# A change to a kernel

A Trainium2 kernel in raw Bass. Each change is traced through the code before it is run; then its result is given, and at the end why.

## The inputs

From the reference program:

~~~python
kernel_name = 'mk_dlrm_tower_d1_rec_r8_a581c6'
~~~

The reference program's inputs, by name, type and shape:

~~~text
r_dense_features: float32 [2048, 128]
ids: int32 [2048, 26]
tbl_0: float32 [1250, 128]
tbl_1: float32 [125000, 128]
tbl_2: float32 [12500, 128]
tbl_3: float32 [1250, 128]
tbl_4: float32 [1000, 128]
tbl_5: float32 [1250, 128]
tbl_6: float32 [1250, 128]
tbl_7: float32 [12500, 128]
tbl_8: float32 [1250, 128]
tbl_9: float32 [1000, 128]
tbl_10: float32 [1250, 128]
tbl_11: float32 [1000, 128]
tbl_12: float32 [1000, 128]
tbl_13: float32 [12500, 128]
tbl_14: float32 [1000, 128]
tbl_15: float32 [1250, 128]
tbl_16: float32 [1250, 128]
tbl_17: float32 [12500, 128]
tbl_18: float32 [12500, 128]
tbl_19: float32 [1250, 128]
tbl_20: float32 [1000, 128]
tbl_21: float32 [1000, 128]
tbl_22: float32 [1250, 128]
tbl_23: float32 [12500, 128]
tbl_24: float32 [12500, 128]
tbl_25: float32 [1000, 128]
W_top1: float32 [607, 512]
b_top1: float32 [512]
W_top2: float32 [512, 256]
b_top2: float32 [256]
W_top3: float32 [256, 1]
~~~

## The kernel

This version passes the check below.

~~~python
from contextlib import ExitStack
import concourse.bass as bass
from concourse import mybir
BATCH, FIELDS, DIM = 2048, 26, 128
VECTORS = FIELDS + 1
PAIRS = VECTORS * (VECTORS - 1) // 2
DELTAS = VECTORS // 2
PAD = 32
TILE = 128
TILES = 2
CHUNK = TILES * TILE
CHUNKS = BATCH // CHUNK
QUADS = 4
GROUPS = TILE // QUADS
CHUNK_GROUPS = CHUNK // QUADS
FIELDS_PER_BANK = 4
BATCHES = -(-VECTORS // FIELDS_PER_BANK)
GROUPS_PER_BANK = 4
GROUPS_PER_STEP = 2 * GROUPS_PER_BANK
STEPS = GROUPS // GROUPS_PER_STEP
HIDDEN1, HIDDEN2 = 512, 256
PAIR_TILES = 3
PAIR_ROWS = PAIRS // PAIR_TILES
WHOLE = PAIR_ROWS // VECTORS
REST = PAIR_ROWS - WHOLE * VECTORS
KTILES = PAIR_TILES + 1
MTILES1, MTILES2 = HIDDEN1 // 128, HIDDEN2 // 128
WRAP = VECTORS + DELTAS
def batch_fields(b):
    return range(b * FIELDS_PER_BANK, min((b + 1) * FIELDS_PER_BANK, VECTORS))
def pair_runs():
    for k in range(PAIR_TILES):
        for w in range(WHOLE):
            yield k, w * VECTORS, k * WHOLE + w + 1, 0, VECTORS
        yield k, WHOLE * VECTORS, DELTAS, k * REST, REST
def build(nc, dense, ids, tables, w1, b1, w2, b2, w3, out):
    fp32, int32 = mybir.dt.float32, mybir.dt.int32
    ALU, ACT = mybir.AluOpType, mybir.ActivationFunctionType
    scratch = nc.dram_tensor("scratch", (128, WRAP, CHUNK_GROUPS), fp32, kind="Internal").ap()
    w1_pairs = w1[0:PAIRS, :].rearrange("(k p) n -> p k n", p=PAIR_ROWS)
    with ExitStack() as ctx:
        def sb(name, shape, dt=fp32):
            return ctx.enter_context(nc.sbuf_tensor(name, shape, dt))
        def ps(name, shape):
            return ctx.enter_context(nc.psum_tensor(name, shape, fp32))
        def sem(name):
            return ctx.enter_context(nc.semaphore(name))
        identity = sb("identity", [128, 128])
        index = [sb(f"index{t}", [TILE, FIELDS], int32) for t in range(TILES)]
        rows = [sb(f"rows{t}", [TILE, VECTORS, DIM]) for t in range(TILES)]
        vectors = [sb(f"vectors{t}", [DIM, TILE, PAD]) for t in range(TILES)]
        products = sb("products", [128, VECTORS, CHUNK_GROUPS])
        features = sb("features", [128, KTILES, CHUNK])
        w1_sb = sb("w1_sb", [128, KTILES, HIDDEN1])
        w1_again = sb("w1_again", [128, HIDDEN1])
        w2_sb = sb("w2_sb", [128, MTILES1, HIDDEN2])
        w3_sb = sb("w3_sb", [128, MTILES2])
        b1_sb = sb("b1_sb", [128, MTILES1])
        b2_sb = sb("b2_sb", [128, MTILES2])
        hidden1 = sb("hidden1", [128, MTILES1, CHUNK])
        hidden2 = sb("hidden2", [128, MTILES2, CHUNK])
        y_sb = sb("y_sb", [1, BATCH])
        transposed = ps("transposed", [128, 2, FIELDS_PER_BANK, TILE])
        gram = ps("gram", [128, 2, 2, 512])
        mlp = ps("mlp", [128, 2, 2, CHUNK])
        ids_loaded = [sem(f"ids_loaded{t}") for t in range(TILES)]
        dense_loaded = [sem(f"dense_loaded{t}") for t in range(TILES)]
        rows_loaded = [[sem(f"rows_loaded{t}_{b}") for b in range(BATCHES)] for t in range(TILES)]
        identity_made = sem("identity_made")
        pads_zeroed = sem("pads_zeroed")
        weights_loaded = sem("weights_loaded")
        weights_summed = sem("weights_summed")
        batch_transposed = sem("batch_transposed")
        batch_kept = sem("batch_kept")
        step_multiplied = sem("step_multiplied")
        step_kept = sem("step_kept")
        scratch_written = sem("scratch_written")
        pairs_loaded = sem("pairs_loaded")
        layer_multiplied = sem("layer_multiplied")
        layer_kept = sem("layer_kept")
        out_written = sem("out_written")
        TR = TILES * BATCHES
        GR = TILES * STEPS
        SCRATCH_DMAS = 2
        PAIR_DMAS = len(list(pair_runs()))
        WEIGHT_DMAS = 7
        LAYER = 4
        block = ctx.enter_context(nc.Block())
        @block.sync
        def _(sp):
            def load_tile(at, t):
                sp.dma_start(index[t][:, :], ids[bass.ds(at, TILE), :]).then_inc(ids_loaded[t], 16)
                sp.dma_start(rows[t][:, 0, :], dense[bass.ds(at, TILE), :]).then_inc(dense_loaded[t], 16)
            def reorder(chunk):
                sp.wait_ge(step_kept, chunk * GR + (2 + GR))
                sp.dma_start(scratch[:, 0:VECTORS, :], products[:, :, :]).then_inc(scratch_written, 16)
                sp.dma_start(scratch[:, VECTORS:WRAP, :], products[:, 0:WRAP - VECTORS, :])\
                    .then_inc(scratch_written, 16)
                sp.wait_ge(scratch_written, 16 * SCRATCH_DMAS + chunk * (16 * SCRATCH_DMAS))
                for k, row, delta, i, count in pair_runs():
                    pairs = bass.AP(scratch.tensor, i * WRAP * CHUNK_GROUPS + (i + delta) * CHUNK_GROUPS,
                                    [[(WRAP + 1) * CHUNK_GROUPS, count],
                                     [PAD * WRAP * CHUNK_GROUPS, QUADS], [1, CHUNK_GROUPS]])
                    into = features[row:row + count, k, :].rearrange("p (q g) -> p q g", q=QUADS)
                    sp.dma_start(into, pairs).then_inc(pairs_loaded, 16)
            for t in range(TILES):
                load_tile(t * TILE, t)
            with sp.Fori(0, CHUNKS - 1) as c:
                for t in range(TILES):
                    at = sp.snap(c * CHUNK + (CHUNK + t * TILE))
                    sp.wait_ge(batch_transposed, c * TR + (t + 1) * BATCHES)
                    load_tile(at, t)
                reorder(c)
            reorder(CHUNKS - 1)
            sp.wait_ge(layer_kept, LAYER * CHUNKS)
            sp.dma_start(out.rearrange("b o -> o b"), y_sb[:, :]).then_inc(out_written, 16)
            sp.wait_ge(out_written, 16)
        @block.gpsimd
        def _(pool):
            nc.gpsimd.memset(identity[:, :], 0.0).then_inc(identity_made, 1)
            pool.wait_ge(identity_made, 1)
            nc.gpsimd.affine_select(out=identity[:, :], in_=identity[:, :], compare_op=ALU.not_equal, fill=1.0,
                                    base=0, pattern=[[-1, 128]], channel_multiplier=1).then_inc(identity_made, 1)
            def gather(t, b):
                for v in batch_fields(b):
                    if v:
                        pool.indirect_dma_start(
                            rows[t][:, v, :], None, tables[v - 1][:, :],
                            bass.IndirectOffsetOnAxis(ap=index[t][:, v - 1:v], axis=0),
                        ).then_inc(rows_loaded[t][b], 16)
            for t in range(TILES):
                pool.wait_ge(ids_loaded[t], 16)
                for b in range(BATCHES):
                    gather(t, b)
            batches = pool.alloc_register("batches")
            pool.reg_mov(batches, 1)
            with pool.Fori(0, CHUNKS - 1) as c:
                for t in range(TILES):
                    for b in range(BATCHES):
                        count = pool.snap(batches)
                        if b == 0:
                            pool.wait_ge(ids_loaded[t], c * 16 + 32)
                        pool.wait_ge(batch_transposed, count)
                        pool.reg_add(batches, batches, 1)
                        gather(t, b)
        @block.tensor
        def _(pe):
            pe.wait_ge(identity_made, 2)
            pe.wait_ge(pads_zeroed, TILES)
            def transpose_batch(c, t, b):
                n = t * BATCHES + b
                fields = batch_fields(b)
                gathers = len(fields) - (b == 0)
                pe.wait_ge(rows_loaded[t][b], c * (16 * gathers) + 16 * gathers)
                if b == 0:
                    pe.wait_ge(dense_loaded[t], c * 16 + 16)
                pe.wait_ge(batch_kept, c * TR + (n + 1))
                for v in fields:
                    last = nc.tensor.transpose(transposed[:, n % 2, v % FIELDS_PER_BANK, :],
                                               rows[t][:, v, :], identity[:, :])
                last.then_inc(batch_transposed, 1)
            def multiply_step(c, t, s):
                n = t * STEPS + s
                if s == 0:
                    pe.wait_ge(batch_kept, c * TR + ((t + 1) * BATCHES + 2))
                pe.wait_ge(step_kept, c * GR + (n + 1))
                for g in range(GROUPS_PER_STEP):
                    at = (s * GROUPS_PER_STEP + g) * QUADS
                    bank, col = divmod(g, GROUPS_PER_BANK)
                    col *= QUADS * VECTORS
                    four = vectors[t][:, at:at + QUADS, :]
                    last = nc.tensor.matmul(gram[:, n % 2, bank, col:col + QUADS * VECTORS],
                                            four.rearrange("d s v -> d (s v)"), four[:, :, 0:VECTORS],
                                            start=True, stop=True)
                last.then_inc(step_multiplied, 1)
            def layers(c):
                pe.wait_ge(pairs_loaded, c * (16 * PAIR_DMAS) + 16 * PAIR_DMAS)
                for m in range(MTILES1):
                    for k in range(KTILES):
                        height = PAIR_ROWS if k < PAIR_TILES else DIM
                        last = nc.tensor.matmul(mlp[:, m // 2, m % 2, :],
                                                w1_sb[0:height, k, m * 128:(m + 1) * 128],
                                                features[0:height, k, :], start=(k == 0), stop=(k == KTILES - 1))
                    if m % 2:
                        last.then_inc(layer_multiplied, 1)
                pe.wait_ge(layer_kept, c * LAYER + 2)
                for m in range(MTILES2):
                    for k in range(MTILES1):
                        last = nc.tensor.matmul(mlp[:, 0, m, :], w2_sb[:, k, m * 128:(m + 1) * 128],
                                                hidden1[:, k, :], start=(k == 0), stop=(k == MTILES1 - 1))
                last.then_inc(layer_multiplied, 1)
                pe.wait_ge(layer_kept, c * LAYER + 3)
                for k in range(MTILES2):
                    last = nc.tensor.matmul(mlp[0:1, 1, 0, :], w3_sb[:, k:k + 1], hidden2[:, k, :],
                                            start=(k == 0), stop=(k == MTILES2 - 1))
                last.then_inc(layer_multiplied, 1)
            pe.wait_ge(weights_loaded, 16 * WEIGHT_DMAS)
            pe.wait_ge(weights_summed, 1)
            with pe.Fori(0, CHUNKS) as c:
                for t in range(TILES):
                    for b in range(BATCHES):
                        transpose_batch(c, t, b)
                    for s in range(STEPS):
                        multiply_step(c, t, s)
                layers(c)
        @block.vector
        def _(dve):
            for t in range(TILES):
                nc.vector.memset(vectors[t][:, :, VECTORS:PAD], 0.0).then_inc(pads_zeroed, 1)
            dve.sem_inc(batch_kept, 2)
            dve.wait_ge(weights_loaded, 16 * WEIGHT_DMAS)
            nc.vector.tensor_tensor(w1_sb[:, PAIR_TILES, :], w1_sb[:, PAIR_TILES, :], w1_again[:, :], ALU.add)\
                .then_inc(weights_summed, 1)
            with dve.Fori(0, CHUNKS) as c:
                for t in range(TILES):
                    for b in range(BATCHES):
                        n = t * BATCHES + b
                        fields = batch_fields(b)
                        dve.wait_ge(batch_transposed, c * TR + (n + 1))
                        if b == 0:
                            nc.vector.tensor_copy(
                                features[:, PAIR_TILES, :]
                                .rearrange("d (q t g) -> d t g q", q=QUADS, t=TILES)[:, t, :, :],
                                transposed[:, n % 2, 0, :].rearrange("d (g q) -> d g q", q=QUADS))
                        nc.vector.tensor_copy(
                            vectors[t][:, :, fields[0]:fields[-1] + 1].rearrange("d s v -> d v s"),
                            transposed[:, n % 2, 0:len(fields), :]).then_inc(batch_kept, 1)
        @block.scalar
        def _(act):
            act.sem_inc(step_kept, 2)
            for into, source in (
                (w1_sb[0:PAIR_ROWS, 0:PAIR_TILES, :], w1_pairs),
                (w1_sb[:, PAIR_TILES, :], w1[PAIRS:PAIRS + DIM, :]),
                (w1_again[:, :], w1[PAIRS + DIM:PAIRS + 2 * DIM, :]),
                (w2_sb[:, :, :], w2.rearrange("(k p) n -> p k n", p=128)),
                (w3_sb[:, :], w3),
                (b1_sb[:, :], b1),
                (b2_sb[:, :], b2),
            ):
                act.dma_start(into, source).then_inc(weights_loaded, 16)
            act.wait_ge(weights_loaded, 16 * WEIGHT_DMAS)
            with act.Fori(0, CHUNKS) as c:
                for t in range(TILES):
                    for s in range(STEPS):
                        n = t * STEPS + s
                        first = t * GROUPS + s * GROUPS_PER_STEP
                        act.wait_ge(step_multiplied, c * GR + (n + 1))
                        for q in range(QUADS):
                            part = slice(PAD * q, PAD * (q + 1))
                            block_q = gram[part, n % 2, :, 0:GROUPS_PER_BANK * QUADS * VECTORS]\
                                .rearrange("p b (g x) -> p b g x", g=GROUPS_PER_BANK)[:, :, :, q * VECTORS:(q + 1) * VECTORS]
                            into = products[part, :, first:first + GROUPS_PER_STEP]\
                                .rearrange("p j (b g) -> p b g j", b=2)
                            last = nc.scalar.activation(into, block_q, ACT.Copy)
                        last.then_inc(step_kept, 1)
                for half in range(2):
                    act.wait_ge(layer_multiplied, c * LAYER + (half + 1))
                    for m in range(2 * half, 2 * half + 2):
                        last = nc.scalar.activation(hidden1[:, m, :], mlp[:, half, m % 2, :], ACT.Relu,
                                                    bias=b1_sb[:, m:m + 1])
                    last.then_inc(layer_kept, 1)
                act.wait_ge(layer_multiplied, c * LAYER + 3)
                for m in range(MTILES2):
                    last = nc.scalar.activation(hidden2[:, m, :], mlp[:, 0, m, :], ACT.Relu, bias=b2_sb[:, m:m + 1])
                last.then_inc(layer_kept, 1)
                act.wait_ge(layer_multiplied, c * LAYER + 4)
                nc.scalar.activation(
                    y_sb[:, bass.ds(c * CHUNK, CHUNK)].rearrange("o (t g q) -> o q t g", t=TILES, q=QUADS),
                    mlp[0:1, 1, 0, :].rearrange("o (q t g) -> o q t g", q=QUADS, t=TILES),
                    ACT.Copy).then_inc(layer_kept, 1)
def _w1_order():
    at = {}
    for a in range(VECTORS):
        for b in range(a + 1, VECTORS):
            at[a, b] = DIM + len(at)
    order = []
    for _, _, delta, first, count in pair_runs():
        for i in range(first, first + count):
            j = (i + delta) % VECTORS
            order.append(at[min(i, j), max(i, j)])
    return order + list(range(DIM)) + list(range(DIM + PAIRS, DIM + PAIRS + DIM))
def kernel(**inputs):
    import numpy as _np
    import concourse.bacc as _bacc
    from concourse import mybir as _mybir
    from concourse.bass_utils import run_bass_kernel_spmd as _run
    nc = _bacc.Bacc("TRN2", target_bir_lowering=False, num_devices=1)
    arrays = {}
    def declare(name, a):
        arrays[f"in_{name}_dram"] = _np.ascontiguousarray(a)
        return nc.dram_tensor(f"in_{name}_dram", a.shape, _mybir.dt.from_np(a.dtype), kind="ExternalInput").ap()
    dense = declare("dense", inputs["r_dense_features"])
    ids = declare("ids", inputs["ids"])
    tables = [declare(f"tbl_{f}", inputs[f"tbl_{f}"]) for f in range(FIELDS)]
    w1 = declare("w1", _np.asarray(inputs["W_top1"])[_w1_order()])
    def columns(name):
        return declare(name, _np.asarray(inputs[name]).reshape(-1, 128).T)
    rest = [columns("b_top1"), declare("W_top2", inputs["W_top2"]), columns("b_top2"), columns("W_top3")]
    out = nc.dram_tensor("out_0_dram", (BATCH, 1), _mybir.dt.float32, kind="ExternalOutput").ap()
    build(nc, dense, ids, tables, w1, *rest, out)
    r = _run(nc, [arrays], core_ids=[0])
    return r.results[0]["out_0_dram"]
~~~

## The check

Each version is built for the chip and then run in the instruction-level simulator with its race detector on. The run must end, and the outputs must be finite and agree with the reference within bounds. A version can fail by a data race, a semaphore race, a deadlock, NaN or inf, wrong values, a read of memory that it has not written, or a refusal by the build. The simulator fills memory that was never written with NaN and refuses most reads of bytes that still belong to an earlier tile. The race detector takes semaphore waits and drains, with what follows from them, as order. Queue order serves between TensorE's matmuls and transposes, except in the row-tile case below; on another engine it does not order a compute instruction's write after an earlier compute instruction's read, whatever the distance. It also counts as data races, when nothing orders them, two engines on one PSUM bank and 32-partition quadrant, reads included; two matmuls from different row tiles of one tiling mode into one bank and quadrant; and two Pool instructions in which different Q7 cores both read or both write the same 16 partitions, the cores being counted from each operand's start partition. A wait on an engine's compute instruction covers its earlier compute instructions. Most reads of SBUF or PSUM bytes last written under another tensor's name are refused, padding included.

## Change 1, to the kernel above

~~~diff
--- before.py
+++ after.py
@@ -1,8 +1,17 @@
 from contextlib import ExitStack
 import concourse.bass as bass
 from concourse import mybir
-BATCH, FIELDS, DIM = 2048, 26, 128
+BATCH, DIM = 2048, 128
+ROWS = (1250, 125000, 12500, 1250, 1000, 1250, 1250, 12500, 1250, 1000, 1250, 1000, 1000, 12500, 1000, 1250,
+        1250, 12500, 12500, 1250, 1000, 1000, 1250, 12500, 12500, 1000)
+FIELDS = len(ROWS)
+SHORT = 1000
+GATHERED = [f for f in range(FIELDS) if ROWS[f] != SHORT]
+ONE_HOT = [f for f in range(FIELDS) if ROWS[f] == SHORT]
+PARTS = 8
+PART_ROWS = SHORT // PARTS
 VECTORS = FIELDS + 1
+TRANSPOSED = 1 + len(GATHERED)
 PAIRS = VECTORS * (VECTORS - 1) // 2
 DELTAS = VECTORS // 2
 PAD = 32
@@ -13,31 +22,33 @@
 QUADS = 4
 GROUPS = TILE // QUADS
 CHUNK_GROUPS = CHUNK // QUADS
-FIELDS_PER_BANK = 4
-BATCHES = -(-VECTORS // FIELDS_PER_BANK)
-GROUPS_PER_BANK = 4
-GROUPS_PER_STEP = 2 * GROUPS_PER_BANK
-STEPS = GROUPS // GROUPS_PER_STEP
+BANK = 512
+BATCH_VECTORS = BANK // TILE
+BATCHES = -(-TRANSPOSED // BATCH_VECTORS)
+HOT_FIELDS = BANK // CHUNK
+HOT_BATCHES = -(-len(ONE_HOT) // HOT_FIELDS)
+HOT_BUFFERS = 4
+BANK_GROUPS = 4
+STEP_GROUPS = 2 * BANK_GROUPS
+STEPS = GROUPS // STEP_GROUPS
+STEP_FIELDS = 2 * BANK // CHUNK
+INDEX_STEPS = len(ONE_HOT) // STEP_FIELDS
 HIDDEN1, HIDDEN2 = 512, 256
 PAIR_TILES = 3
 PAIR_ROWS = PAIRS // PAIR_TILES
-WHOLE = PAIR_ROWS // VECTORS
-REST = PAIR_ROWS - WHOLE * VECTORS
 KTILES = PAIR_TILES + 1
 MTILES1, MTILES2 = HIDDEN1 // 128, HIDDEN2 // 128
-WRAP = VECTORS + DELTAS
-def batch_fields(b):
-    return range(b * FIELDS_PER_BANK, min((b + 1) * FIELDS_PER_BANK, VECTORS))
-def pair_runs():
-    for k in range(PAIR_TILES):
-        for w in range(WHOLE):
-            yield k, w * VECTORS, k * WHOLE + w + 1, 0, VECTORS
-        yield k, WHOLE * VECTORS, DELTAS, k * REST, REST
+STAGES = 4
+WRAP = VECTORS + DELTAS - 1
+SLOT = QUADS * CHUNK_GROUPS
+SLOTS = VECTORS * WRAP + (VECTORS + 1) * (VECTORS - 1) + 1
+FIRST_SLOT = VECTORS * (WRAP - DELTAS)
+def batch_vectors(b):
+    return range(b * BATCH_VECTORS, min((b + 1) * BATCH_VECTORS, TRANSPOSED))
 def build(nc, dense, ids, tables, w1, b1, w2, b2, w3, out):
-    fp32, int32 = mybir.dt.float32, mybir.dt.int32
+    fp32, fp32r, fp16, int32 = mybir.dt.float32, mybir.dt.float32r, mybir.dt.float16, mybir.dt.int32
     ALU, ACT = mybir.AluOpType, mybir.ActivationFunctionType
-    scratch = nc.dram_tensor("scratch", (128, WRAP, CHUNK_GROUPS), fp32, kind="Internal").ap()
-    w1_pairs = w1[0:PAIRS, :].rearrange("(k p) n -> p k n", p=PAIR_ROWS)
+    scratch = nc.dram_tensor("scratch", (SLOTS, QUADS, CHUNK_GROUPS), fp32, kind="Internal").ap()
     with ExitStack() as ctx:
         def sb(name, shape, dt=fp32):
             return ctx.enter_context(nc.sbuf_tensor(name, shape, dt))
@@ -46,9 +57,18 @@
         def sem(name):
             return ctx.enter_context(nc.semaphore(name))
         identity = sb("identity", [128, 128])
+        identity16 = sb("identity16", [128, 128], fp16)
+        row_of_int = sb("row_of_int", [128, PARTS], int32)
+        row_of = sb("row_of", [128, PARTS])
+        ids_sb = sb("ids_sb", [TILE, BATCH // TILE, FIELDS], int32)
         index = [sb(f"index{t}", [TILE, FIELDS], int32) for t in range(TILES)]
-        rows = [sb(f"rows{t}", [TILE, VECTORS, DIM]) for t in range(TILES)]
-        vectors = [sb(f"vectors{t}", [DIM, TILE, PAD]) for t in range(TILES)]
+        hot_ids = sb("hot_ids", [TILE, TILES, len(ONE_HOT)], fp16)
+        hot_ids_all = sb("hot_ids_all", [128, len(ONE_HOT), CHUNK])
+        one_hot = sb("one_hot", [PART_ROWS, HOT_BUFFERS, PARTS, CHUNK], fp32r)
+        high = sb("high", [PART_ROWS, len(ONE_HOT), PARTS, DIM], fp32r)
+        low = sb("low", [PART_ROWS, len(ONE_HOT), PARTS, DIM], fp32r)
+        rows = [sb(f"rows{t}", [TILE, TRANSPOSED, DIM]) for t in range(TILES)]
+        vectors = sb("vectors", [DIM, CHUNK, PAD])
         products = sb("products", [128, VECTORS, CHUNK_GROUPS])
         features = sb("features", [128, KTILES, CHUNK])
         w1_sb = sb("w1_sb", [128, KTILES, HIDDEN1])
@@ -60,121 +80,206 @@
         hidden1 = sb("hidden1", [128, MTILES1, CHUNK])
         hidden2 = sb("hidden2", [128, MTILES2, CHUNK])
         y_sb = sb("y_sb", [1, BATCH])
-        transposed = ps("transposed", [128, 2, FIELDS_PER_BANK, TILE])
-        gram = ps("gram", [128, 2, 2, 512])
+        stage = [sb(f"stage{n}", [128, PARTS, DIM]) for n in range(2)] + [
+            x[:, :, :].rearrange("p k (h d) -> p (k h) d", d=DIM) for x in (features, hidden1)]
+        moved = ps("moved", [128, 2, BANK])
+        gram = ps("gram", [128, 2, 2, BANK])
         mlp = ps("mlp", [128, 2, 2, CHUNK])
-        ids_loaded = [sem(f"ids_loaded{t}") for t in range(TILES)]
+        ids_loaded = sem("ids_loaded")
         dense_loaded = [sem(f"dense_loaded{t}") for t in range(TILES)]
+        table_loaded = [sem(f"table_loaded{n}") for n in range(STAGES)]
+        weights_loaded = sem("weights_loaded")
+        constants_made = sem("constants_made")
+        identity16_made = sem("identity16_made")
+        index_ready = [sem(f"index_ready{t}") for t in range(TILES)]
+        hot_ids_ready = sem("hot_ids_ready")
         rows_loaded = [[sem(f"rows_loaded{t}_{b}") for b in range(BATCHES)] for t in range(TILES)]
-        identity_made = sem("identity_made")
-        pads_zeroed = sem("pads_zeroed")
-        weights_loaded = sem("weights_loaded")
+        high_made = sem("high_made")
+        low_made = sem("low_made")
+        rows_numbered = sem("rows_numbered")
         weights_summed = sem("weights_summed")
-        batch_transposed = sem("batch_transposed")
+        dense_kept = sem("dense_kept")
+        one_hot_made = sem("one_hot_made")
+        batch_ready = sem("batch_ready")
         batch_kept = sem("batch_kept")
-        step_multiplied = sem("step_multiplied")
+        step_ready = sem("step_ready")
         step_kept = sem("step_kept")
         scratch_written = sem("scratch_written")
         pairs_loaded = sem("pairs_loaded")
-        layer_multiplied = sem("layer_multiplied")
+        layer_ready = sem("layer_ready")
         layer_kept = sem("layer_kept")
         out_written = sem("out_written")
-        TR = TILES * BATCHES
-        GR = TILES * STEPS
-        SCRATCH_DMAS = 2
-        PAIR_DMAS = len(list(pair_runs()))
-        WEIGHT_DMAS = 7
+        CHUNK_BATCHES = TILES * BATCHES + HOT_BATCHES
+        CHUNK_STEPS = TILES * STEPS + INDEX_STEPS
+        assert CHUNK_BATCHES % 2 == CHUNK_STEPS % 2 == HOT_BATCHES % 2 == INDEX_STEPS % 2 == 0
+        SCRATCH_DMAS = 2 * QUADS
+        WEIGHTS = 7
         LAYER = 4
+        CONSTANTS = 5
+        def tile_batch(t, b):
+            return HOT_BATCHES + t * BATCHES + b
+        def hot_batch(n):
+            return HOT_BATCHES + TILES * BATCHES + n
+        def tile_step(t, s, last):
+            return INDEX_STEPS + t * (STEPS + (0 if last else INDEX_STEPS)) + s
+        def index_step(n):
+            return INDEX_STEPS + STEPS + n
+        def chunks(engine, chunk):
+            chunk(0, True, False)
+            with engine.Fori(1, CHUNKS - 1) as c:
+                chunk(c, False, False)
+            chunk(CHUNKS - 1, False, True)
         block = ctx.enter_context(nc.Block())
         @block.sync
         def _(sp):
-            def load_tile(at, t):
-                sp.dma_start(index[t][:, :], ids[bass.ds(at, TILE), :]).then_inc(ids_loaded[t], 16)
+            def load_dense(at, t):
                 sp.dma_start(rows[t][:, 0, :], dense[bass.ds(at, TILE), :]).then_inc(dense_loaded[t], 16)
-            def reorder(chunk):
-                sp.wait_ge(step_kept, chunk * GR + (2 + GR))
-                sp.dma_start(scratch[:, 0:VECTORS, :], products[:, :, :]).then_inc(scratch_written, 16)
-                sp.dma_start(scratch[:, VECTORS:WRAP, :], products[:, 0:WRAP - VECTORS, :])\
-                    .then_inc(scratch_written, 16)
-                sp.wait_ge(scratch_written, 16 * SCRATCH_DMAS + chunk * (16 * SCRATCH_DMAS))
-                for k, row, delta, i, count in pair_runs():
-                    pairs = bass.AP(scratch.tensor, i * WRAP * CHUNK_GROUPS + (i + delta) * CHUNK_GROUPS,
-                                    [[(WRAP + 1) * CHUNK_GROUPS, count],
-                                     [PAD * WRAP * CHUNK_GROUPS, QUADS], [1, CHUNK_GROUPS]])
-                    into = features[row:row + count, k, :].rearrange("p (q g) -> p q g", q=QUADS)
-                    sp.dma_start(into, pairs).then_inc(pairs_loaded, 16)
+            def load_table(n):
+                sp.dma_start(stage[n % STAGES][0:PART_ROWS, :, :],
+                             tables[ONE_HOT[n]].rearrange("(p k) d -> p k d", k=PARTS))\
+                    .then_inc(table_loaded[n % STAGES], 16)
+            sp.dma_start(ids_sb[:, :, :], ids.rearrange("(t p) f -> p t f", p=TILE)).then_inc(ids_loaded, 16)
+            for n in range(STAGES):
+                load_table(n)
             for t in range(TILES):
-                load_tile(t * TILE, t)
-            with sp.Fori(0, CHUNKS - 1) as c:
-                for t in range(TILES):
-                    at = sp.snap(c * CHUNK + (CHUNK + t * TILE))
-                    sp.wait_ge(batch_transposed, c * TR + (t + 1) * BATCHES)
-                    load_tile(at, t)
-                reorder(c)
-            reorder(CHUNKS - 1)
+                load_dense(t * TILE, t)
+            for n in range(STAGES, len(ONE_HOT)):
+                sp.wait_ge(low_made, n - STAGES + 1)
+                load_table(n)
+            for into, source in (
+                (w1_sb[0:PAIR_ROWS, 0:PAIR_TILES, :], w1[0:PAIRS, :].rearrange("(k p) n -> p k n", p=PAIR_ROWS)),
+                (w1_sb[:, PAIR_TILES, :], w1[PAIRS:PAIRS + DIM, :]),
+                (w1_again[:, :], w1[PAIRS + DIM:PAIRS + 2 * DIM, :]),
+                (w2_sb[:, :, :], w2.rearrange("(k p) n -> p k n", p=128)),
+                (w3_sb[:, :], w3),
+                (b1_sb[:, :], b1),
+                (b2_sb[:, :], b2),
+            ):
+                sp.dma_start(into, source).then_inc(weights_loaded, 16)
+            def chunk(c, first, last):
+                if not last:
+                    for t in range(TILES):
+                        at = c * CHUNK + (CHUNK + t * TILE)
+                        if not first:
+                            at = sp.snap(at)
+                        sp.wait_ge(batch_ready, c * CHUNK_BATCHES + (tile_batch(t, 0) + 1))
+                        load_dense(at, t)
+                sp.wait_ge(step_kept, c * CHUNK_STEPS + (2 + tile_step(1, STEPS, last)))
+                for q in range(QUADS):
+                    part = slice(PAD * q, PAD * q + VECTORS)
+                    for first_column, slot in ((0, VECTORS * (WRAP - VECTORS + 1)), (VECTORS - DELTAS, 0)):
+                        into = bass.AP(scratch.tensor, slot * SLOT + q * CHUNK_GROUPS,
+                                       [[(VECTORS + 1) * SLOT, VECTORS], [VECTORS * SLOT, VECTORS - first_column],
+                                        [1, CHUNK_GROUPS]])
+                        sp.dma_start(into, products[part, first_column:VECTORS, :]).then_inc(scratch_written, 16)
+                sp.wait_ge(scratch_written, c * (16 * SCRATCH_DMAS) + 16 * SCRATCH_DMAS)
+                sp.dma_start(features[0:PAIR_ROWS, 0:PAIR_TILES, :],
+                             scratch[FIRST_SLOT:FIRST_SLOT + PAIRS, :, :]
+                             .rearrange("(k p) q g -> p k (q g)", p=PAIR_ROWS)).then_inc(pairs_loaded, 16)
+            chunks(sp, chunk)
             sp.wait_ge(layer_kept, LAYER * CHUNKS)
             sp.dma_start(out.rearrange("b o -> o b"), y_sb[:, :]).then_inc(out_written, 16)
             sp.wait_ge(out_written, 16)
         @block.gpsimd
         def _(pool):
-            nc.gpsimd.memset(identity[:, :], 0.0).then_inc(identity_made, 1)
-            pool.wait_ge(identity_made, 1)
+            nc.gpsimd.memset(identity[:, :], 0.0).then_inc(constants_made, 1)
+            nc.gpsimd.iota(row_of_int[:, :], pattern=[[1, PARTS]], base=0, channel_multiplier=PARTS)\
+                .then_inc(constants_made, 1)
+            nc.gpsimd.memset(vectors[:, 0:TILE, VECTORS:PAD], 0.0).then_inc(constants_made, 1)
+            nc.gpsimd.memset(vectors[:, TILE:CHUNK, VECTORS:PAD], 0.0).then_inc(constants_made, 1)
+            pool.wait_ge(constants_made, CONSTANTS - 1)
             nc.gpsimd.affine_select(out=identity[:, :], in_=identity[:, :], compare_op=ALU.not_equal, fill=1.0,
-                                    base=0, pattern=[[-1, 128]], channel_multiplier=1).then_inc(identity_made, 1)
+                                    base=0, pattern=[[-1, 128]], channel_multiplier=1).then_inc(constants_made, 1)
             def gather(t, b):
-                for v in batch_fields(b):
+                for v in batch_vectors(b):
                     if v:
+                        f = GATHERED[v - 1]
                         pool.indirect_dma_start(
-                            rows[t][:, v, :], None, tables[v - 1][:, :],
-                            bass.IndirectOffsetOnAxis(ap=index[t][:, v - 1:v], axis=0),
+                            rows[t][:, v, :], None, tables[f][:, :],
+                            bass.IndirectOffsetOnAxis(ap=index[t][:, f:f + 1], axis=0),
                         ).then_inc(rows_loaded[t][b], 16)
             for t in range(TILES):
-                pool.wait_ge(ids_loaded[t], 16)
+                pool.wait_ge(index_ready[t], 1)
                 for b in range(BATCHES):
                     gather(t, b)
             batches = pool.alloc_register("batches")
-            pool.reg_mov(batches, 1)
-            with pool.Fori(0, CHUNKS - 1) as c:
+            pool.reg_mov(batches, tile_batch(0, 0) + 1)
+            with pool.Fori(1, CHUNKS) as c:
                 for t in range(TILES):
                     for b in range(BATCHES):
                         count = pool.snap(batches)
                         if b == 0:
-                            pool.wait_ge(ids_loaded[t], c * 16 + 32)
-                        pool.wait_ge(batch_transposed, count)
-                        pool.reg_add(batches, batches, 1)
+                            pool.wait_ge(index_ready[t], c + 1)
+                        pool.wait_ge(batch_ready, count)
+                        at_end = t == TILES - 1 and b == BATCHES - 1
+                        pool.reg_add(batches, batches, 1 + (HOT_BATCHES if at_end else 0))
                         gather(t, b)
         @block.tensor
         def _(pe):
-            pe.wait_ge(identity_made, 2)
-            pe.wait_ge(pads_zeroed, TILES)
             def transpose_batch(c, t, b):
-                n = t * BATCHES + b
-                fields = batch_fields(b)
-                gathers = len(fields) - (b == 0)
+                n = tile_batch(t, b)
+                batch = batch_vectors(b)
+                gathers = len(batch) - (b == 0)
                 pe.wait_ge(rows_loaded[t][b], c * (16 * gathers) + 16 * gathers)
                 if b == 0:
                     pe.wait_ge(dense_loaded[t], c * 16 + 16)
-                pe.wait_ge(batch_kept, c * TR + (n + 1))
-                for v in fields:
-                    last = nc.tensor.transpose(transposed[:, n % 2, v % FIELDS_PER_BANK, :],
-                                               rows[t][:, v, :], identity[:, :])
-                last.then_inc(batch_transposed, 1)
-            def multiply_step(c, t, s):
-                n = t * STEPS + s
-                if s == 0:
-                    pe.wait_ge(batch_kept, c * TR + ((t + 1) * BATCHES + 2))
-                pe.wait_ge(step_kept, c * GR + (n + 1))
-                for g in range(GROUPS_PER_STEP):
-                    at = (s * GROUPS_PER_STEP + g) * QUADS
-                    bank, col = divmod(g, GROUPS_PER_BANK)
-                    col *= QUADS * VECTORS
-                    four = vectors[t][:, at:at + QUADS, :]
-                    last = nc.tensor.matmul(gram[:, n % 2, bank, col:col + QUADS * VECTORS],
-                                            four.rearrange("d s v -> d (s v)"), four[:, :, 0:VECTORS],
-                                            start=True, stop=True)
-                last.then_inc(step_multiplied, 1)
+                pe.wait_ge(batch_kept, c * CHUNK_BATCHES + (n + 1))
+                for m, v in enumerate(batch):
+                    last = nc.tensor.transpose(moved[:, n % 2, m * TILE:(m + 1) * TILE], rows[t][:, v, :],
+                                               identity[:, :])
+                last.then_inc(batch_ready, 1)
+            def multiply(c, t, last_chunk):
+                pe.wait_ge(batch_kept, c * CHUNK_BATCHES + (2 + tile_batch(t, BATCHES)))
+                for s in range(STEPS):
+                    n = tile_step(t, s, last_chunk)
+                    pe.wait_ge(step_kept, c * CHUNK_STEPS + (n + 1))
+                    for g in range(STEP_GROUPS):
+                        at = t * TILE + (s * STEP_GROUPS + g) * QUADS
+                        bank, col = divmod(g, BANK_GROUPS)
+                        col *= QUADS * VECTORS
+                        four = vectors[:, at:at + QUADS, :]
+                        last = nc.tensor.matmul(gram[:, n % 2, bank, col:col + QUADS * VECTORS],
+                                                four.rearrange("d s v -> d (s v)"), four[:, :, 0:VECTORS],
+                                                start=True, stop=True)
+                    last.then_inc(step_ready, 1)
+            def broadcast_indices(c, n0):
+                pe.wait_ge(hot_ids_ready, c + 1)
+                for s in range(INDEX_STEPS):
+                    n = n0 + s
+                    if isinstance(c, int) and c == 0:
+                        pe.wait_ge(step_kept, n + 1)
+                    else:
+                        pe.wait_ge(step_kept, c * CHUNK_STEPS + (n + 1 - CHUNK_STEPS))
+                    for m in range(STEP_FIELDS):
+                        h = s * STEP_FIELDS + m
+                        bank, col = divmod(m * CHUNK, BANK)
+                        for t in range(TILES):
+                            last = nc.tensor.matmul(gram[:, n % 2, bank, col + t * TILE:col + (t + 1) * TILE],
+                                                    hot_ids[:, t, h:h + 1].broadcast_to([TILE, 128]),
+                                                    identity16[:, :], start=True, stop=True)
+                    last.then_inc(step_ready, 1)
+            def look_up(c, n0):
+                for h in range(len(ONE_HOT)):
+                    if isinstance(c, int) and c == 0:
+                        kept = n0 + h // HOT_FIELDS + 1
+                        pe.wait_ge(low_made, h + 1)
+                    else:
+                        kept = c * CHUNK_BATCHES + (n0 + h // HOT_FIELDS + 1 - CHUNK_BATCHES)
+                    if h % HOT_FIELDS == 0:
+                        pe.wait_ge(batch_kept, kept)
+                    pe.wait_ge(one_hot_made, c * len(ONE_HOT) + (h + 1))
+                    n, m = n0 + h // HOT_FIELDS, h % HOT_FIELDS
+                    for part in (high, low):
+                        for k in range(PARTS):
+                            last = nc.tensor.matmul(moved[:, n % 2, m * CHUNK:(m + 1) * CHUNK], part[:, h, k, :],
+                                                    one_hot[:, h % HOT_BUFFERS, k, :],
+                                                    start=(part is high and k == 0),
+                                                    stop=(part is low and k == PARTS - 1))
+                    if m == HOT_FIELDS - 1:
+                        last.then_inc(batch_ready, 1)
             def layers(c):
-                pe.wait_ge(pairs_loaded, c * (16 * PAIR_DMAS) + 16 * PAIR_DMAS)
+                pe.wait_ge(pairs_loaded, c * 16 + 16)
+                pe.wait_ge(dense_kept, c + 1)
                 for m in range(MTILES1):
                     for k in range(KTILES):
                         height = PAIR_ROWS if k < PAIR_TILES else DIM
@@ -182,102 +287,198 @@
                                                 w1_sb[0:height, k, m * 128:(m + 1) * 128],
                                                 features[0:height, k, :], start=(k == 0), stop=(k == KTILES - 1))
                     if m % 2:
-                        last.then_inc(layer_multiplied, 1)
+                        last.then_inc(layer_ready, 1)
                 pe.wait_ge(layer_kept, c * LAYER + 2)
                 for m in range(MTILES2):
                     for k in range(MTILES1):
                         last = nc.tensor.matmul(mlp[:, 0, m, :], w2_sb[:, k, m * 128:(m + 1) * 128],
                                                 hidden1[:, k, :], start=(k == 0), stop=(k == MTILES1 - 1))
-                last.then_inc(layer_multiplied, 1)
+                last.then_inc(layer_ready, 1)
                 pe.wait_ge(layer_kept, c * LAYER + 3)
                 for k in range(MTILES2):
                     last = nc.tensor.matmul(mlp[0:1, 1, 0, :], w3_sb[:, k:k + 1], hidden2[:, k, :],
                                             start=(k == 0), stop=(k == MTILES2 - 1))
-                last.then_inc(layer_multiplied, 1)
-            pe.wait_ge(weights_loaded, 16 * WEIGHT_DMAS)
-            pe.wait_ge(weights_summed, 1)
-            with pe.Fori(0, CHUNKS) as c:
-                for t in range(TILES):
-                    for b in range(BATCHES):
-                        transpose_batch(c, t, b)
-                    for s in range(STEPS):
-                        multiply_step(c, t, s)
-                layers(c)
+                last.then_inc(layer_ready, 1)
+            def chunk(c, first, last):
+                for b in range(BATCHES):
+                    transpose_batch(c, 0, b)
+                multiply(c, 0, last)
+                if not last:
+                    broadcast_indices(c + 1, index_step(0))
+                if first:
+                    pe.wait_ge(weights_summed, 1)
+                else:
+                    layers(c - 1)
+                for b in range(BATCHES):
+                    transpose_batch(c, 1, b)
+                multiply(c, 1, last)
+                if not last:
+                    look_up(c + 1, hot_batch(0))
+            pe.wait_ge(identity16_made, 1)
+            broadcast_indices(0, 0)
+            look_up(0, 0)
+            chunks(pe, chunk)
+            layers(CHUNKS - 1)
         @block.vector
         def _(dve):
+            def ready_index(tile, t):
+                nc.vector.tensor_copy(index[t][:, :], ids_sb[:, tile, :]).then_inc(index_ready[t], 1)
+            def ready_hot_ids(tiles):
+                runs = []
+                for h, f in enumerate(ONE_HOT):
+                    if runs and ONE_HOT[runs[-1][0]] + runs[-1][1] == f:
+                        runs[-1][1] += 1
+                    else:
+                        runs.append([h, 1])
+                for h, count in runs:
+                    last = nc.vector.tensor_copy(hot_ids[:, :, h:h + count],
+                                                 ids_sb[:, tiles, ONE_HOT[h]:ONE_HOT[h] + count])
+                last.then_inc(hot_ids_ready, 1)
+            def make_one_hot(h):
+                for k in range(PARTS):
+                    last = nc.vector.tensor_scalar(one_hot[:, h % HOT_BUFFERS, k, :], hot_ids_all[0:PART_ROWS, h, :],
+                                                   row_of[0:PART_ROWS, k:k + 1], None, ALU.is_equal)
+                last.then_inc(one_hot_made, 1)
+            def keep_tile(c, t):
+                for b in range(BATCHES):
+                    n = tile_batch(t, b)
+                    batch = batch_vectors(b)
+                    dve.wait_ge(batch_ready, c * CHUNK_BATCHES + (n + 1))
+                    nc.vector.tensor_copy(
+                        vectors[:, t * TILE:(t + 1) * TILE, batch[0]:batch[-1] + 1].rearrange("d s v -> d v s"),
+                        moved[:, n % 2, 0:len(batch) * TILE].rearrange("d (v s) -> d v s", s=TILE))\
+                        .then_inc(batch_kept, 1)
+            def keep_hot(c, n0, j):
+                n = n0 + j
+                if isinstance(c, int) and c == 0:
+                    dve.wait_ge(batch_ready, n + 1)
+                else:
+                    dve.wait_ge(batch_ready, c * CHUNK_BATCHES + (n + 1 - CHUNK_BATCHES))
+                v = TRANSPOSED + j * HOT_FIELDS
+                nc.vector.tensor_copy(vectors[:, :, v:v + HOT_FIELDS].rearrange("d s v -> d v s"),
+                                      moved[:, n % 2, :].rearrange("d (v s) -> d v s", s=CHUNK)).then_inc(batch_kept, 1)
+            def keep_lookups(c, n0):
+                made = HOT_BUFFERS
+                for j in range(HOT_BATCHES):
+                    keep_hot(c, n0, j)
+                    for _ in range(HOT_FIELDS):
+                        if made < len(ONE_HOT):
+                            make_one_hot(made)
+                            made += 1
+            def split(h):
+                dve.wait_ge(high_made, h + 1)
+                nc.vector.tensor_tensor(low[:, h, :, :], stage[h % STAGES][0:PART_ROWS, :, :],
+                                        high[:, h, :, :].bitcast(fp32), ALU.subtract).then_inc(low_made, 1)
+            dve.sem_inc(batch_kept, 2)
+            dve.wait_ge(ids_loaded, 16)
             for t in range(TILES):
-                nc.vector.memset(vectors[t][:, :, VECTORS:PAD], 0.0).then_inc(pads_zeroed, 1)
-            dve.sem_inc(batch_kept, 2)
-            dve.wait_ge(weights_loaded, 16 * WEIGHT_DMAS)
+                ready_index(t, t)
+            ready_hot_ids(slice(0, TILES))
+            dve.wait_ge(constants_made, CONSTANTS)
+            nc.vector.tensor_copy(row_of[:, :], row_of_int[:, :]).then_inc(rows_numbered, 1)
+            nc.vector.tensor_copy(identity16[:, :], identity[:, :]).then_inc(identity16_made, 1)
+            dve.wait_ge(rows_numbered, 1)
+            for h in range(HOT_BUFFERS):
+                split(h)
+                if h % STEP_FIELDS == 0:
+                    dve.wait_ge(step_kept, 2 + h // STEP_FIELDS + 1)
+                make_one_hot(h)
+            for h in range(HOT_BUFFERS, len(ONE_HOT)):
+                split(h)
+            dve.wait_ge(step_kept, 2 + INDEX_STEPS)
+            keep_lookups(0, 0)
+            dve.wait_ge(weights_loaded, 16 * WEIGHTS)
             nc.vector.tensor_tensor(w1_sb[:, PAIR_TILES, :], w1_sb[:, PAIR_TILES, :], w1_again[:, :], ALU.add)\
                 .then_inc(weights_summed, 1)
-            with dve.Fori(0, CHUNKS) as c:
-                for t in range(TILES):
-                    for b in range(BATCHES):
-                        n = t * BATCHES + b
-                        fields = batch_fields(b)
-                        dve.wait_ge(batch_transposed, c * TR + (n + 1))
-                        if b == 0:
-                            nc.vector.tensor_copy(
-                                features[:, PAIR_TILES, :]
-                                .rearrange("d (q t g) -> d t g q", q=QUADS, t=TILES)[:, t, :, :],
-                                transposed[:, n % 2, 0, :].rearrange("d (g q) -> d g q", q=QUADS))
-                        nc.vector.tensor_copy(
-                            vectors[t][:, :, fields[0]:fields[-1] + 1].rearrange("d s v -> d v s"),
-                            transposed[:, n % 2, 0:len(fields), :]).then_inc(batch_kept, 1)
+            def chunk(c, first, last):
+                if not last:
+                    tile = c * TILES + TILES
+                    if not first:
+                        tile = dve.snap(tile)
+                    ready_hot_ids(slice(tile, tile + TILES) if first else bass.ds(tile, TILES))
+                keep_tile(c, 0)
+                if not last:
+                    ready_index(tile if first else bass.ds(tile, 1), 0)
+                    dve.wait_ge(step_kept, c * CHUNK_STEPS + (2 + index_step(INDEX_STEPS)))
+                    for h in range(HOT_BUFFERS):
+                        make_one_hot(h)
+                keep_tile(c, 1)
+                if not last:
+                    ready_index(tile + 1 if first else bass.ds(tile + 1, 1), 1)
+                dve.wait_ge(batch_kept, c * CHUNK_BATCHES + (2 + tile_batch(1, BATCHES)))
+                nc.vector.tensor_copy(features[:, PAIR_TILES, :].rearrange("d (q g) -> d q g", q=QUADS),
+                                      vectors[:, :, 0].rearrange("d (g q) -> d q g", q=QUADS)).then_inc(dense_kept, 1)
+                if not last:
+                    keep_lookups(c + 1, hot_batch(0))
+            chunks(dve, chunk)
         @block.scalar
         def _(act):
             act.sem_inc(step_kept, 2)
-            for into, source in (
-                (w1_sb[0:PAIR_ROWS, 0:PAIR_TILES, :], w1_pairs),
-                (w1_sb[:, PAIR_TILES, :], w1[PAIRS:PAIRS + DIM, :]),
-                (w1_again[:, :], w1[PAIRS + DIM:PAIRS + 2 * DIM, :]),
-                (w2_sb[:, :, :], w2.rearrange("(k p) n -> p k n", p=128)),
-                (w3_sb[:, :], w3),
-                (b1_sb[:, :], b1),
-                (b2_sb[:, :], b2),
-            ):
-                act.dma_start(into, source).then_inc(weights_loaded, 16)
-            act.wait_ge(weights_loaded, 16 * WEIGHT_DMAS)
-            with act.Fori(0, CHUNKS) as c:
-                for t in range(TILES):
-                    for s in range(STEPS):
-                        n = t * STEPS + s
-                        first = t * GROUPS + s * GROUPS_PER_STEP
-                        act.wait_ge(step_multiplied, c * GR + (n + 1))
-                        for q in range(QUADS):
-                            part = slice(PAD * q, PAD * (q + 1))
-                            block_q = gram[part, n % 2, :, 0:GROUPS_PER_BANK * QUADS * VECTORS]\
-                                .rearrange("p b (g x) -> p b g x", g=GROUPS_PER_BANK)[:, :, :, q * VECTORS:(q + 1) * VECTORS]
-                            into = products[part, :, first:first + GROUPS_PER_STEP]\
-                                .rearrange("p j (b g) -> p b g j", b=2)
-                            last = nc.scalar.activation(into, block_q, ACT.Copy)
-                        last.then_inc(step_kept, 1)
+            def keep_indices(c, n0):
+                for s in range(INDEX_STEPS):
+                    n = n0 + s
+                    if isinstance(c, int) and c == 0:
+                        act.wait_ge(step_ready, n + 1)
+                    else:
+                        act.wait_ge(step_ready, c * CHUNK_STEPS + (n + 1 - CHUNK_STEPS))
+                    nc.scalar.activation(
+                        hot_ids_all[:, s * STEP_FIELDS:(s + 1) * STEP_FIELDS, :].rearrange("p f s -> p (f s)"),
+                        gram[:, n % 2, :, :].rearrange("p b x -> p (b x)"), ACT.Copy).then_inc(step_kept, 1)
+            def keep_products(c, t, last_chunk):
+                for s in range(STEPS):
+                    n = tile_step(t, s, last_chunk)
+                    first = t * GROUPS + s * STEP_GROUPS
+                    act.wait_ge(step_ready, c * CHUNK_STEPS + (n + 1))
+                    for q in range(QUADS):
+                        part = slice(PAD * q, PAD * (q + 1))
+                        same = gram[part, n % 2, :, 0:BANK_GROUPS * QUADS * VECTORS]\
+                            .rearrange("p b (g x) -> p b g x", g=BANK_GROUPS)[:, :, :, q * VECTORS:(q + 1) * VECTORS]
+                        into = products[part, ::-1, first:first + STEP_GROUPS].rearrange("p j (b g) -> p b g j", b=2)
+                        last = nc.scalar.activation(into, same, ACT.Copy)
+                    last.then_inc(step_kept, 1)
+            def keep_layers(c, at):
                 for half in range(2):
-                    act.wait_ge(layer_multiplied, c * LAYER + (half + 1))
+                    act.wait_ge(layer_ready, c * LAYER + (half + 1))
                     for m in range(2 * half, 2 * half + 2):
                         last = nc.scalar.activation(hidden1[:, m, :], mlp[:, half, m % 2, :], ACT.Relu,
                                                     bias=b1_sb[:, m:m + 1])
                     last.then_inc(layer_kept, 1)
-                act.wait_ge(layer_multiplied, c * LAYER + 3)
+                act.wait_ge(layer_ready, c * LAYER + 3)
                 for m in range(MTILES2):
                     last = nc.scalar.activation(hidden2[:, m, :], mlp[:, 0, m, :], ACT.Relu, bias=b2_sb[:, m:m + 1])
                 last.then_inc(layer_kept, 1)
-                act.wait_ge(layer_multiplied, c * LAYER + 4)
+                act.wait_ge(layer_ready, c * LAYER + 4)
                 nc.scalar.activation(
-                    y_sb[:, bass.ds(c * CHUNK, CHUNK)].rearrange("o (t g q) -> o q t g", t=TILES, q=QUADS),
-                    mlp[0:1, 1, 0, :].rearrange("o (q t g) -> o q t g", q=QUADS, t=TILES),
-                    ACT.Copy).then_inc(layer_kept, 1)
+                    y_sb[:, bass.ds(at, CHUNK)].rearrange("o (g q) -> o q g", q=QUADS),
+                    mlp[0:1, 1, 0, :].rearrange("o (q g) -> o q g", q=QUADS), ACT.Copy).then_inc(layer_kept, 1)
+            def chunk(c, first, last):
+                if not first:
+                    act.wait_ge(scratch_written, c * (16 * SCRATCH_DMAS))
+                keep_products(c, 0, last)
+                if not last:
+                    keep_indices(c + 1, index_step(0))
+                if not first:
+                    keep_layers(c - 1, c * CHUNK - CHUNK)
+                keep_products(c, 1, last)
+            keep_indices(0, 0)
+            for h in range(len(ONE_HOT)):
+                act.wait_ge(table_loaded[h % STAGES], 16 * (h // STAGES + 1))
+                nc.scalar.activation(high[:, h, :, :], stage[h % STAGES][0:PART_ROWS, :, :], ACT.Copy)\
+                    .then_inc(high_made, 1)
+            act.wait_ge(weights_loaded, 16 * WEIGHTS)
+            chunks(act, chunk)
+            keep_layers(CHUNKS - 1, (CHUNKS - 1) * CHUNK)
 def _w1_order():
     at = {}
     for a in range(VECTORS):
         for b in range(a + 1, VECTORS):
             at[a, b] = DIM + len(at)
+    reference = [0] + [f + 1 for f in GATHERED + ONE_HOT]
     order = []
-    for _, _, delta, first, count in pair_runs():
-        for i in range(first, first + count):
-            j = (i + delta) % VECTORS
-            order.append(at[min(i, j), max(i, j)])
+    for delta in range(DELTAS, 0, -1):
+        for i in range(VECTORS):
+            a, b = reference[i], reference[(i + delta) % VECTORS]
+            order.append(at[min(a, b), max(a, b)])
     return order + list(range(DIM)) + list(range(DIM + PAIRS, DIM + PAIRS + DIM))
 def kernel(**inputs):
     import numpy as _np
~~~

### Trace

1. The hunks in diff order.
   - Constants: 8 `ONE_HOT` fields, 18 `GATHERED`, `TRANSPOSED`=19, `BATCHES`=5, `HOT_BATCHES`=4, `STEPS`=4, `INDEX_STEPS`=2, so `CHUNK_BATCHES`=14 and `CHUNK_STEPS`=10. `scratch` becomes slots.
   - Buffers: `identity16`, `row_of`, `ids_sb`, `hot_ids`, `hot_ids_all`, `one_hot`, `high`, `low`, one `vectors`. `stage` has 2 new buffers and 2 aliases on `features` and `hidden1`. `transposed` becomes `moved`.
   - Semaphores are renamed and added.
   - SP: table loads, weights, skewed scratch writes, one pair load.
   - Pool: constants and gathers with a new count.
   - PE: `broadcast_indices`, `look_up`, pipelined layers.
   - DVE: index copies, one-hot, split, keeps.
   - ACT: index keeps, `high`, reversed products, delayed layers.
   - `_w1_order`: a new order.

2. Space in bytes per partition. Constants and ids 512+256+32+32+1664+208+32=2736; `hot_ids_all` 8192; `one_hot`, `high`, `low` 98304; rows 19456; `vectors` 32768; `products` 6912; `features` 4096; weights and biases 8192+2048+4096+32=14368; hidden 6144; `y_sb` 8192; two stages 8192. The total is 209360 against about 212,800, leaving about 3,400, enough for padding of the few tiny tensors. PSUM: 2+4+2 banks, all 8.

3. Are the index values exact? Ids up to 999 fit fp16. With `hot_ids[:, t, h:h+1].broadcast_to([TILE, 128])` stationary and `identity16` moving, column n gives id n on all 128 partitions. Field m lands in bank m//2 at column 0 or 256, and the whole-gram read has order m*256+t*128+s, matching "p (f s)". The table row p*8+k matches iota with multiplier 8.

4. Is the lookup arithmetic sound? `high` is an fp32r rounding, `low` the remainder, and each is multiplied by 0 or 1 into fp32. Sixteen matmuls form one group per field. Two fields share a bank, but field 1 starts after field 0 has finished, and the Trainium skill says `first_mm` clears bits, not data. Group 0 stays intact.

5. Step counters. `step_kept` starts at 2, and step n waits n+1, so step n-2 is kept. Chunk 0: index steps 0,1; tile 0 2–5; next indices 6,7 (the wait is 10+7-10=7); tile 1 8–11. Chunk 1 tile 0 starts at 10+2=12, contiguous. In chunk 7 the last flag puts tile 1 at 76–79; SP waits 70+2+10=82, which is 80 steps plus 2. Gram parity is kept because 10 is even.

6. Batch counters. Hot 0–3, tiles 4–8 and 9–13, next hot 14–17, next tile 18. PE's hot wait for c=1 is 14+(14+1-14)=15, which is n+1. Pool's register runs 5..14, then adds 5 to give 19, equal to 14+5 for c=2. These agree.

7. Start-up: can it lock? DVE makes `hot_ids` and `identity16` before any wait on ACT. PE broadcasts, ACT keeps indices and then makes `high`. DVE `split(0)` waits `high_made` 1, then `step_kept` 3 (index step 0 kept). SP's fifth table waits `low_made` 1. No cycle appears. PE `look_up` h=4 waits `one_hot_made` 5, which follows DVE keeping batch 0; batch 0 needs only fields 0 and 1.

8. One-hot reuse: fields 4,5 overwrite buffers 0,1 after `keep_hot` j=0, whose `batch_ready` follows field 1's last matmul. The next chunk's 0–3 come after all four hot batches. `hot_ids_all` is overwritten by ACT only after `step_ready` from PE, which had passed `one_hot_made` for all 8 fields. `hot_ids` is overwritten after the lookup batches, which PE issues behind the broadcasts.

9. Is DVE's read of `vectors[:, :, 0]` ordered before its own later `keep_tile(c+1, 0)` write? Queue order would not serve. Between them lies `keep_lookups`, and PE's first tile-0 transpose waits `batch_kept` at 14(c+1)+5, i.e. hot batches 0–2 kept, instructions after that read; DVE then waits `batch_ready`. Ordered. PE reads by `multiply(c, 1)` precede `look_up`, whose `batch_ready` gates `keep_hot`.

10. Aliases. `features` holds tables 2 and 6, `hidden1` 3 and 7. PE's `look_up` passed `low_made` 8, and later DVE, SP and ACT writes wait on PE results or on `step_kept` behind them. Names stay those of the same tensors, so no foreign bytes are read. PE reads rows 0:117 of `features` for pairs, all loaded.

11. Scratch slots. Reversed products put column j at 26-j. The first DMA writes 351+28i+27(26-j)=27(39+i-j)+i, top 1781 of 1782. The second has j≤12 and writes 27(12+i-j)+i. Equality for one i would need j=j'+27, impossible. Reading 702..1052 gives row 13-delta, partner (i+delta) mod 27: the wrapped partner is at most 12, so it is present. This matches `_w1_order`.

12. Scratch timing. SP waits the full 128 per chunk before reading. Rewriting in chunk c waits `step_kept` of tile 1, behind `layers(c-1)` and its `pairs_loaded`. `products` is guarded by `act.wait_ge(scratch_written, c * (16 * SCRATCH_DMAS))`. `features` rewrites are behind the same PE order.

13. `mlp` bank 1: does `layers(c)` overtake ACT's y read of c-1? PE first waits `step_kept` for products issued on ACT after `keep_layers(c-1)`. In chunk 7, step 79 waits 80, which covers step 77, after `keep_layers(6)`. The final `pairs_loaded` wait follows too.

14. Index rewrite: `ready_index` for t follows `keep_tile(c, t)`, whose transposes waited all 18 gathers. Pads: DVE waits `constants_made` 5, and PE `identity16_made`. The Pool constants all start at partition 0, and `affine_select` waits 4.

15. Legality. The dynamic form `ids_sb[:, bass.ds(tile, 1), :]` has a unit dim where `index[t]` is 2-D; the element counts agree at 26. `::-1` gives a negative element step within the free dimension, and dim 0 stays whole. Whether the builder insists on equal ranks is not shown. The Trainium skill does not say.

16. Weighing: no printed line gives a race, a stalled count or a wrong slot. The riskiest access is the DVE write of `vectors` column 0 after its dense read, closed by PE's `batch_kept` wait behind `keep_hot`. The remaining doubt is a builder refusal over the unit-dim copy. A pass is the forecast.

Verdict before the run: it passes the check (chance of passing: 75 in 100).

### Result

The version passed the check.

## Why change 1 passed

A near version deadlocked:

~~~text
DeadlockException: Deadlock detected!
simulate(): machine quiescent with 52 timeline(s) still parked — deadlock:
  core 0 I-140: parked on SemWait { wait: SyncWait { sync_type: semaphore, id: 132, ant_name: Some("step_kept"), wait_mode: sem_ge_imm, wait_value: Some(84), wait_reg: None }, receive_overhead_ns: 0 }
  core 0 I-1460: parked on SemWait { wait: SyncWait { sync_type: semaphore, id: 132, ant_name: Some("step_kept"), wait_mode: sem_ge_imm, wait_value: Some(79), wait_reg: None }, receive_overhead_ns: 29 }
[cut]
~~~

From that version to this one:

~~~diff
--- before.py
+++ after.py
@@ -121,6 +121,6 @@
         def hot_batch(n):
             return HOT_BATCHES + TILES * BATCHES + n
-        def tile_step(t, s):
-            return INDEX_STEPS + t * (STEPS + INDEX_STEPS) + s
+        def tile_step(t, s, last):
+            return INDEX_STEPS + t * (STEPS + (0 if last else INDEX_STEPS)) + s
         def index_step(n):
             return INDEX_STEPS + STEPS + n
@@ -165,5 +165,5 @@
                         sp.wait_ge(batch_ready, c * CHUNK_BATCHES + (tile_batch(t, 0) + 1))
                         load_dense(at, t)
-                sp.wait_ge(step_kept, c * CHUNK_STEPS + (2 + tile_step(1, STEPS)))
+                sp.wait_ge(step_kept, c * CHUNK_STEPS + (2 + tile_step(1, STEPS, last)))
                 for q in range(QUADS):
                     part = slice(PAD * q, PAD * q + VECTORS)
@@ -229,8 +229,8 @@
                                                identity[:, :])
                 last.then_inc(batch_ready, 1)
-            def multiply(c, t):
+            def multiply(c, t, last_chunk):
                 pe.wait_ge(batch_kept, c * CHUNK_BATCHES + (2 + tile_batch(t, BATCHES)))
                 for s in range(STEPS):
-                    n = tile_step(t, s)
+                    n = tile_step(t, s, last_chunk)
                     pe.wait_ge(step_kept, c * CHUNK_STEPS + (n + 1))
                     for g in range(STEP_GROUPS):
@@ -303,5 +303,5 @@
                 for b in range(BATCHES):
                     transpose_batch(c, 0, b)
-                multiply(c, 0)
+                multiply(c, 0, last)
                 if not last:
                     broadcast_indices(c + 1, index_step(0))
@@ -312,5 +312,5 @@
                 for b in range(BATCHES):
                     transpose_batch(c, 1, b)
-                multiply(c, 1)
+                multiply(c, 1, last)
                 if not last:
                     look_up(c + 1, hot_batch(0))
@@ -425,7 +425,7 @@
                         hot_ids_all[:, s * STEP_FIELDS:(s + 1) * STEP_FIELDS, :].rearrange("p f s -> p (f s)"),
                         gram[:, n % 2, :, :].rearrange("p b x -> p (b x)"), ACT.Copy).then_inc(step_kept, 1)
-            def keep_products(c, t):
+            def keep_products(c, t, last_chunk):
                 for s in range(STEPS):
-                    n = tile_step(t, s)
+                    n = tile_step(t, s, last_chunk)
                     first = t * GROUPS + s * STEP_GROUPS
                     act.wait_ge(step_ready, c * CHUNK_STEPS + (n + 1))
@@ -455,10 +455,10 @@
                 if not first:
                     act.wait_ge(scratch_written, c * (16 * SCRATCH_DMAS))
-                keep_products(c, 0)
+                keep_products(c, 0, last)
                 if not last:
                     keep_indices(c + 1, index_step(0))
                 if not first:
                     keep_layers(c - 1, c * CHUNK - CHUNK)
-                keep_products(c, 1)
+                keep_products(c, 1, last)
             keep_indices(0, 0)
             for h in range(len(ONE_HOT)):
~~~

The place most easily broken is the count of `step_kept` in the last chunk. Chunks 0 to 6 each make ten gram steps: four for tile 0, two next-chunk index steps, four for tile 1. Chunk 7 makes only eight, since `if not last:` skips `broadcast_indices` and `keep_indices`. The line that keeps it right is `return INDEX_STEPS + t * (STEPS + (0 if last else INDEX_STEPS)) + s`.

Before chunk 7 the semaphore holds 2 from `sem_inc`, 2 first index steps and 70, so 74; tile 0 brings it to 78. Now tile 1 waits 77 to 80, and SP waits 70 + 2 + 10 = 82, exactly the final total.

The near version's `t * (STEPS + INDEX_STEPS)` numbered those steps 78 to 81. PE would wait 70 + 8 + 1 = 79 against 78, and SP 70 + 2 + 12 = 84. The message shows both values: I-1460 parked on 79 (likely PE's first tile-1 step) and I-140 on 84 (likely SP). ACT issues the next increment only after that PE step, so nothing can raise the count.

The deciding rule, that a `wait_ge` needs increments some engine still issues, comes from the code and is confirmed by the message. The passing version on a chip: not run.

The trace in hindsight. The forecast was right. Step 5 decided it: it placed chunk 7's tile 1 at steps 76–79 and SP's wait at 82, equal to "80 steps plus 2", the count the near version missed. Step 13 used the same numbering. The result settles step 15's doubt: the builder accepted the unit-dim `bass.ds(tile, 1)` copy into the 2-D `index[t]`. Step 15 rested on unprinted builder behaviour. Step 16's riskiest access, the dense column of `vectors`, was also closed correctly by step 9, though the near failure lay in the step count.

To carry over. When a loop is software-pipelined and its last trip is peeled without the prefetch, recount every semaphore target in that trip on each engine that increments or waits, including the closing DMA wait.
